# First layernorm's normalise step moved from ScalarE to GpSimd for batches 1 to 7, with the output projections, V projections and residual steps re-timed around the shared `misc` PSUM bank

A Trainium2 kernel in raw Bass, reviewed for correctness before it was run.

## The reference

~~~python
import numpy as np
import jax
import jax.numpy as jnp
def _softmax(x, axis=-1):
    return jax.nn.softmax(x, axis=axis)
def _gelu(x):
    return jax.nn.gelu(x, approximate=True)
def _silu(x):
    return jax.nn.silu(x)
def _sigmoid(x):
    return jax.nn.sigmoid(x)
def _layernorm(x, axis=-1, eps=1e-05):
    m = jnp.mean(x, axis=axis, keepdims=True)
    v = jnp.var(x, axis=axis, keepdims=True)
    return (x - m) / jnp.sqrt(v + eps)
def _scatter_add(tgt, idx, src, axis=0):
    return tgt.at[idx].add(src)
def _segment_sum(src, seg, n):
    return jax.ops.segment_sum(src, seg, n)
kernel_name = 'mk_adj_ffn_d1_adj_r2_a26942'
def setup_inputs(seed: int=0):
    np.random.seed(seed)
    _w = jnp.asarray
    def _rec_inputs():
        import jax
        import jax.numpy as jnp
        _gk = jax.random.key(seed)
        x = -0.0005207 + 1.001 * jax.random.normal(jax.random.fold_in(_gk, 1), (8, 1024, 128), jnp.float32)
        _a = jax.random.bernoulli(jax.random.fold_in(_gk, 2), 0.0078125, (1024, 1024))
        adj = _a.astype(jnp.int32)
        return (x, adj)
    x, adj = _rec_inputs()
    def _L0_gnn_setup():
        import jax, jax.numpy as jnp
        import numpy as np
        import math
        CHUNK = 128
        NUM_HEADS = 4
        EPS = 1e-05
        key = jax.random.key(seed)
        ks = jax.random.split(key, 12)
        B, N, F = (4, 1024, 128)
        x = jax.random.normal(ks[0], (B, N, F), dtype=jnp.float32)
        adj_matrix = jax.random.randint(ks[1], (N, N), 0, 2, dtype=jnp.int32)
        s = 1.0 / math.sqrt(F)
        Wq = jax.random.normal(ks[2], (F, F), dtype=jnp.float32) * s
        bq = jnp.zeros((F,), dtype=jnp.float32)
        Wk = jax.random.normal(ks[3], (F, F), dtype=jnp.float32) * s
        bk = jnp.zeros((F,), dtype=jnp.float32)
        Wv = jax.random.normal(ks[4], (F, F), dtype=jnp.float32) * s
        bv = jnp.zeros((F,), dtype=jnp.float32)
        Wo = jax.random.normal(ks[5], (F, F), dtype=jnp.float32) * s
        bo = jnp.zeros((F,), dtype=jnp.float32)
        gamma = jnp.ones((F,), dtype=jnp.float32)
        beta = jnp.zeros((F,), dtype=jnp.float32)
        return {'x': x, 'adj_matrix': adj_matrix, 'Wq': Wq, 'bq': bq, 'Wk': Wk, 'bk': bk, 'Wv': Wv, 'bv': bv, 'Wo': Wo, 'bo': bo, 'gamma': gamma, 'beta': beta}
    _L0_gnn_all = _L0_gnn_setup()
    _L0_gnn_in = {k: v for k, v in _L0_gnn_all.items() if k in ('Wq', 'bq', 'Wk', 'bk', 'Wv', 'bv', 'Wo', 'bo', 'gamma', 'beta')}
    del _L0_gnn_all
    def _L0_ffn_setup():
        import jax, jax.numpy as jnp
        import numpy as np
        D_MODEL = 128
        EXPERT_DIM = 256
        NUM_EXPERTS = 8
        TOP_K = 2
        SEQ_LEN = 1024
        BATCH = 2
        key = jax.random.key(seed)
        ks = jax.random.split(key, 8)
        s = 0.02
        x = jax.random.normal(ks[0], (SEQ_LEN, BATCH, D_MODEL), dtype=jnp.float32)
        Wg = jax.random.normal(ks[1], (D_MODEL, NUM_EXPERTS), dtype=jnp.float32) * s
        bg = jax.random.normal(ks[2], (NUM_EXPERTS,), dtype=jnp.float32) * s
        bias = jnp.zeros((NUM_EXPERTS,), dtype=jnp.float32)
        W1 = jax.random.normal(ks[3], (NUM_EXPERTS, D_MODEL, EXPERT_DIM), dtype=jnp.float32) * s
        b1 = jax.random.normal(ks[4], (NUM_EXPERTS, EXPERT_DIM), dtype=jnp.float32) * s
        W2 = jax.random.normal(ks[5], (NUM_EXPERTS, EXPERT_DIM, D_MODEL), dtype=jnp.float32) * s
        b2 = jax.random.normal(ks[6], (NUM_EXPERTS, D_MODEL), dtype=jnp.float32) * s
        return {'x': x, 'Wg': Wg, 'bg': bg, 'bias': bias, 'W1': W1, 'b1': b1, 'W2': W2, 'b2': b2}
    _L0_ffn_all = _L0_ffn_setup()
    _L0_ffn_in = {k: v for k, v in _L0_ffn_all.items() if k in ('Wg', 'bg', 'bias', 'W1', 'b1', 'W2', 'b2')}
    del _L0_ffn_all
    return {'x': x, 'adj': adj, 'L0_gnn_Wq': _L0_gnn_in['Wq'], 'L0_gnn_bq': _L0_gnn_in['bq'], 'L0_gnn_Wk': _L0_gnn_in['Wk'], 'L0_gnn_bk': _L0_gnn_in['bk'], 'L0_gnn_Wv': _L0_gnn_in['Wv'], 'L0_gnn_bv': _L0_gnn_in['bv'], 'L0_gnn_Wo': _L0_gnn_in['Wo'], 'L0_gnn_bo': _L0_gnn_in['bo'], 'L0_gnn_gamma': _L0_gnn_in['gamma'], 'L0_gnn_beta': _L0_gnn_in['beta'], 'L0_ffn_Wg': _L0_ffn_in['Wg'], 'L0_ffn_bg': _L0_ffn_in['bg'], 'L0_ffn_bias': _L0_ffn_in['bias'], 'L0_ffn_W1': _L0_ffn_in['W1'], 'L0_ffn_b1': _L0_ffn_in['b1'], 'L0_ffn_W2': _L0_ffn_in['W2'], 'L0_ffn_b2': _L0_ffn_in['b2']}
def reference(x, adj, L0_gnn_Wq, L0_gnn_bq, L0_gnn_Wk, L0_gnn_bk, L0_gnn_Wv, L0_gnn_bv, L0_gnn_Wo, L0_gnn_bo, L0_gnn_gamma, L0_gnn_beta, L0_ffn_Wg, L0_ffn_bg, L0_ffn_bias, L0_ffn_W1, L0_ffn_b1, L0_ffn_W2, L0_ffn_b2):
    import jax
    import jax.numpy as jnp
    def _L0_gnn_ref(x, adj_matrix, Wq, bq, Wk, bk, Wv, bv, Wo, bo, gamma, beta):
        import jax, jax.numpy as jnp
        import numpy as np
        import math
        CHUNK = 128
        NUM_HEADS = 4
        EPS = 1e-05
        B, N, Fin = x.shape
        H = NUM_HEADS
        Dout = Wq.shape[0]
        Dh = Dout // H
        Nc = N // CHUNK
        q = (x @ Wq.T + bq).reshape(B, N, H, Dh).transpose(0, 2, 1, 3)
        k = (x @ Wk.T + bk).reshape(B, N, H, Dh).transpose(0, 2, 1, 3)
        v = (x @ Wv.T + bv).reshape(B, N, H, Dh).transpose(0, 2, 1, 3)
        kc = k.reshape(B, H, Nc, CHUNK, Dh)
        vc = v.reshape(B, H, Nc, CHUNK, Dh)
        scores = jnp.einsum('bhnd,bhjcd->bhnjc', q, kc) / jnp.sqrt(jnp.asarray(Dh, dtype=q.dtype))
        scores = jnp.clip(scores, -10.0, 10.0)
        mask = adj_matrix.reshape(N, Nc, CHUNK)[None, None]
        scores = jnp.where(mask == 0, jnp.asarray(-10.0, scores.dtype), scores)
        attn = jax.nn.softmax(scores, axis=-1)
        ctx = jnp.einsum('bhnjc,bhjcd->bhnd', attn, vc)
        ctx = ctx.transpose(0, 2, 1, 3).reshape(B, N, Dout)
        out = ctx @ Wo.T + bo
        out = out + x
        mu = jnp.mean(out, axis=-1, keepdims=True)
        var = jnp.mean(jnp.square(out - mu), axis=-1, keepdims=True)
        out = (out - mu) * jax.lax.rsqrt(var + EPS) * gamma + beta
        return out
    def _L0_ffn_ref(x, Wg, bg, bias, W1, b1, W2, b2):
        import jax, jax.numpy as jnp
        import numpy as np
        D_MODEL = 128
        EXPERT_DIM = 256
        NUM_EXPERTS = 8
        TOP_K = 2
        SEQ_LEN = 1024
        BATCH = 2
        x_flat = x.reshape(-1, D_MODEL)
        gate_logits = x_flat @ Wg + bg + bias
        topk_vals, topk_idx = jax.lax.top_k(gate_logits, TOP_K)
        topk_w = jax.nn.softmax(topk_vals, axis=-1)
        combine = (jax.nn.one_hot(topk_idx, NUM_EXPERTS, dtype=x.dtype) * topk_w[..., None]).sum(axis=1)
        h = jax.nn.relu(jnp.einsum('td,edh->teh', x_flat, W1) + b1)
        y = jnp.einsum('teh,ehd->ted', h, W2) + b2
        out = jnp.einsum('ted,te->td', y, combine)
        return out.reshape(x.shape)
    x = x + _L0_gnn_ref(_layernorm(x, axis=-1), adj, L0_gnn_Wq, L0_gnn_bq, L0_gnn_Wk, L0_gnn_bk, L0_gnn_Wv, L0_gnn_bv, L0_gnn_Wo, L0_gnn_bo, L0_gnn_gamma, L0_gnn_beta)
    x = x + _L0_ffn_ref(_layernorm(x, axis=-1), L0_ffn_Wg, L0_ffn_bg, L0_ffn_bias, L0_ffn_W1, L0_ffn_b1, L0_ffn_W2, L0_ffn_b2)
    return x
_drawn_inputs = setup_inputs
def setup_inputs(seed=0):
    import zlib
    import numpy as np
    out = dict(_drawn_inputs(seed))
    spreads = {'L0_gnn_bq': (0.0, 0.603),
     'L0_gnn_bk': (0.0, 2.0),
     'L0_gnn_bv': (0.0, 0.1),
     'L0_gnn_bo': (0.0, 0.324),
     'L0_gnn_gamma': (1.0, 0.2),
     'L0_gnn_beta': (0.0, 0.1),
     'L0_ffn_bias': (0.0, 0.454)}
    factors = {'L0_ffn_Wg': 2.889,
     'L0_ffn_bg': 8.0,
     'L0_ffn_W1': 3.173,
     'L0_ffn_b1': 29.873,
     'L0_ffn_b2': 6.49}
    for name, (base, spread) in spreads.items():
        noise = np.random.default_rng([zlib.crc32(name.encode()), seed]).standard_normal(out[name].shape)
        drawn = base * np.exp(spread * noise) if base else spread * noise
        out[name] = jnp.asarray(drawn.astype(out[name].dtype))
    for name, factor in factors.items():
        out[name] = (out[name] * factor).astype(out[name].dtype)
    return out
~~~

## The kernel before

This version passed the check below.

Parts that the change does not touch are left out, as marked.

~~~python
from contextlib import ExitStack
import numpy as np
import concourse.bass as bass
from concourse import mybir
F32 = mybir.dt.float32
F32R = mybir.dt.float32r
BF16 = mybir.dt.bfloat16
I32 = mybir.dt.int32
ALU = mybir.AluOpType
ACT = mybir.ActivationFunctionType
AX = mybir.AxisListType
P = 128
B, N, D = 8, 1024, 128
H = 4
DH = D // H
TB = N // P
TILES = B * TB
QC = 512
NQ = N // QC
G = NQ * TB
E, HID = 8, 256
HC = HID // P
CH = B * N // QC
TC = QC // P
EPS = 1e-5
LOW = float(np.exp(np.float32(-10.0)))
HIGH = float(np.exp(np.float32(10.0)))
QK_PIECES = ((0, 0), (1, 0), (1, 1), (0, 1))
EXP_LN_SET = "natural_log_exp_and_others"
SCALE = float(DH) ** -0.5
STACK_DMAS = 2 * H * 4
FW_DMAS = 8
STQ_DMAS = H * 4
BEFORE_EXP = 14
TOP_STEPS = 22
# ... lines 36 to 38 left out
ADDS = G - NQ
def adds_to(g):
    return g - g // TB
def build(nc, t):
    ctx = ExitStack()
    with ctx:
        def sb(name, shape, dt=F32, where=ctx):
            return where.enter_context(nc.sbuf_tensor(name, shape, dt))
        def sem(name):
            return ctx.enter_context(nc.semaphore(name))
# ... lines 49 to 121 left out
        sc = [ctx.enter_context(nc.psum_tensor(f"scores{i}", [P, 2, QC], F32)) for i in range(2)]
        pctx = [ctx.enter_context(nc.psum_tensor(f"pctx{i}", [P, QC], F32)) for i in range(2)]
        pden = ctx.enter_context(nc.psum_tensor("pden", [P, QC], F32))
        misc = ctx.enter_context(nc.psum_tensor("misc", [P, QC], F32))
        mask_banks = [sc[i][:, k, :].bitcast(BF16) for i in range(2) for k in range(2)]
        s_x0, s_x, s_adj, s_w, s_fw = (sem(f"s_{n}_loaded") for n in ("x0", "x", "adj", "w", "fw"))
        s_stk = [sem(f"s_stack{i}") for i in range(2)]
        s_stq = [sem(f"s_stack_q_end{i}") for i in range(2)]
        s_id0, s_id = sem("s_id0"), sem("s_ident")
        s_wT, s_wTe = sem("s_wT"), sem("s_wT_copied")
        s_bo, s_boe = sem("s_bo"), sem("s_bo_ready")
        s_a01, s_mT, s_mk = sem("s_adj01"), sem("s_maskT"), sem("s_bound")
        s_st1, s_r1, s_xn, s_xb = sem("s_stats1"), sem("s_rstd1"), sem("s_xn"), sem("s_xn_bo")
        s_T, s_Te = sem("s_xT"), sem("s_xT_copied")
        s_QK, s_hi, s_lo = sem("s_qk"), sem("s_qk_biased"), sem("s_parts")
        s_upper = sem("s_upper_part")
        s_V, s_Ve = sem("s_v"), sem("s_v_copied")
        s_S, s_e, s_p, s_U = sem("s_scores"), sem("s_exp"), sem("s_probs"), sem("s_pctx")
        s_den, s_ln, s_R, s_pc, s_add = (sem(f"s_{n}") for n in ("pden", "lnden", "rden", "part_ctx", "ctxs"))
        s_O, s_res = sem("s_oproj"), sem("s_res")
        s_st2, s_r2, s_ln2, s_x1 = sem("s_stats2"), sem("s_rstd2"), sem("s_ln2"), sem("s_x1")
        s_c1, s_c2 = sem("s_tile_stats1"), sem("s_tile_stats2")
        s_pick, s_r8 = sem("s_pick"), sem("s_rank8")
        s_wp = sem("s_weight_parts")
        s_c3, s_st3, s_r3, s_x2 = sem("s_tile_stats3"), sem("s_stats3"), sem("s_rstd3"), sem("s_x2")
        s_x2T, s_x2s, s_x2h, s_x2l = (sem(f"s_{n}") for n in ("x2T", "x2T_copied", "x2_upper", "x2_parts"))
        s_g, s_top, s_d2 = sem("s_gates"), sem("s_top2_steps"), sem("s_exp_difference")
        s_cTT, s_cT, s_cb = sem("s_combT"), sem("s_combT_copied"), sem("s_weight_spread")
        s_up, s_relu, s_m, s_hh = (sem(f"s_{n}") for n in ("up", "relu", "weighted", "hidden_upper"))
        s_hl = [sem(f"s_hidden_lower{k}") for k in range(HC)]
        s_dn, s_ye, s_oT, s_oa, s_o = (sem(f"s_{n}") for n in ("down", "y_copied", "y_turned", "y_added", "out"))
        block = ctx.enter_context(nc.Block())
        def in_pairs(eng, count, body):
# ... lines 155 to 171 left out
        def _(sp):
            xv = t["x"].rearrange("b (n p) d -> p (b n) d", p=P)
            sp.dma_start(xall[:, 0:TB, :], xv[:, 0:TB, :]).then_inc(s_x0, 16)
            for n, w in enumerate("qkvo"):
                sp.dma_start(wraw[:, n, :], t[f"L0_gnn_W{w}"]).then_inc(s_w, 16)
# ... lines 177 to 180 left out
            sp.dma_start(adj_in, t["adj"].rearrange("(j p) k -> p j k", p=P)).then_inc(s_adj, 16)
            sp.dma_start(xall[:, TB:, :], xv[:, TB:, :]).then_inc(s_x, 16)
            def stacks(p, half, par):
                if not (isinstance(p, int) and p < 2):
                    sp.wait_ge(s_S, (p - 1) * (H * G))
                for n, cols, pieces, done in ((0, slice(0, QC), 1, s_stk), (1, slice(0, N), 3, s_stk),
                                              (0, slice(QC, N), 4, s_stq)):
                    for lower, written in enumerate((s_upper, s_lo)):
                        sp.wait_ge(written, p * 4 + pieces)
                        for g in ((lower, lower + 2) if n else (2 * lower, 2 * lower + 1)):
                            for h in range(H):
                                sp.dma_start(stack[par][n][DH * g:DH * (g + 1), h, cols].bitcast(F32),
                                             parts[n][lower][DH * h:DH * (h + 1), cols].bitcast(F32))\
                                    .then_inc(done[par], 16)
            def batch(b, half, par):
                if not last(b):
                    stacks(b + 1, half + (1 if par else 0), 1 - par)
                    return
                sp.wait_ge(s_stk[par], B // 2 * (16 * STACK_DMAS))
                sp.wait_ge(s_Ve, B * 2)
                sp.wait_ge(s_xb, B * 2)
                sp.dma_start(w1_raw[:, :, :, :].rearrange("p e c d -> p e (c d)"),
                             t["L0_ffn_W1"].rearrange("e d f -> d e f")).then_inc(s_fw, 16)
# ... lines 204 to 216 left out
            with sp.Fori(0, CH) as c:
                sp.wait_ge(s_oa, c + 1)
                sp.dma_start(ov[:, bass.ts(c, TC), :], xall[:, bass.ts(c, TC), :]).then_inc(s_o, 16)
            sp.wait_ge(s_o, CH * 16)
        @block.gpsimd
        def _(pool):
# ... lines 223 to 228 left out
                pool.affine_select(out=m[:, :], in_=m[:, :], compare_op=ALU.not_equal, fill=1.0, base=0,
                                   pattern=[[-1, P]], channel_multiplier=1).then_inc(s_id, 1)
            def rstd_of(mv, rstd, shift, done, k):
                pool.tensor_scalar(mv[:, :, 1], mv[:, :, 1], 1.0, EPS, ALU.mult, ALU.add)
                pool.tensor_scalar(mv[:, :, 0], mv[:, :, 0], -1.0, 0.0, ALU.mult, ALU.add).then_inc(done, 1)
                pool.wait_ge(done, k * 3 + 1)
                pool.tensor_tensor(rstd[:, :], mv[:, :, 1], neghalf[:, 0:mv.shape[1]], ALU.pow).then_inc(done, 1)
                pool.wait_ge(done, k * 3 + 2)
                pool.tensor_tensor(shift[:, :], mv[:, :, 0], rstd[:, :], ALU.mult).then_inc(done, 1)
            def rstd1_of(p):
                wait_apart(pool, s_st1, p + 1)
                rstd_of(mv1[:, :, :], rstd1, shift1, s_r1, p)
            def x_beta(p):
                wait_apart(pool, s_xn, p * 4 + 4)
                xb = xall[:, bass.ts(p, TB), :]
                pool.tensor_tensor(xb, xb, beta[:, :].unsqueeze(1).to_broadcast([P, TB, D]), ALU.add)\
                    .then_inc(s_xb, 1)
            def xn_bias(p, par):
                if not (isinstance(p, int) and p < 2):
                    pool.wait_ge(s_res, p * 2 - 2)
                pool.tensor_tensor(xnb[par][:, :, :], xn[:, :, :],
                                   bo_all[:, :].unsqueeze(1).to_broadcast([P, TB, D]), ALU.add).then_inc(s_xb, 1)
            def split(p, n):
                wait_apart(pool, s_hi, p * 4 + n + 1)
                which, c = QK_PIECES[n]
                upper, lower = (part[:, QC * c:QC * (c + 1)] for part in parts[which])
                pool.tensor_scalar(upper, lower.bitcast(F32), 1.0, 0.0, ALU.mult, ALU.add).then_inc(s_upper, 1)
                wait_apart(pool, s_upper, p * 4 + n + 1)
                pool.tensor_tensor(lower, lower.bitcast(F32), upper.bitcast(F32), ALU.subtract).then_inc(s_lo, 1)
            def norm2(b, qc, step):
                k = b * NQ + qc
                if step == 0:
                    wait_apart(pool, s_st2, k + 1)
                    rstd_of(mv2[:, qc, :, :], rstd2, shift2, s_r2, k)
                elif step == 1:
                    wait_apart(pool, s_r2, k * 3 + 3)
                    for n in range(TC):
# ... lines 266 to 268 left out
                elif step == 2:
                    wait_apart(pool, s_ln2, k * 2 + 1)
                    pool.tensor_tensor(res[qc][:, :, :], res[qc][:, :, :],
                                       gamma[:, :].unsqueeze(1).to_broadcast([P, TC, D]), ALU.mult).then_inc(s_ln2, 1)
                else:
                    wait_apart(pool, s_ln2, k * 2 + 2)
                    xq = xall[:, bass.ds(b * TB + qc * TC, TC), :]
                    pool.tensor_tensor(xq, xq, res[qc][:, :, :], ALU.add).then_inc(s_x1, 1)
            def add_context(b, g):
                if g % TB == 0:
# ... lines 279 to 282 left out
                pool.tensor_tensor(ctxs[g // TB][:, :], ctxs[g // TB][:, :], part_ctx[(adds_to(g) - 1) % 2][:, :],
                                   ALU.add).then_inc(s_add, 1)
            def into_parts(raw, parts, n):
                upper, lower = parts
                pool.tensor_scalar(upper, raw, 1.0, 0.0, ALU.mult, ALU.add).then_inc(s_wp, 1)
                pool.wait_ge(s_wp, 2 * n + 1)
                pool.tensor_tensor(lower, raw, upper.bitcast(F32), ALU.subtract).then_inc(s_wp, 1)
            def weight_parts(n):
# ... lines 291 to 295 left out
                into_parts(raw[:, experts, :, :], [part[:, experts, :, :] for part in w], n)
            def pick_rows(step):
                if step == 0:
                    pool.memset(pick_raw[:, :, :], 0.0).then_inc(s_pick, 1)
                elif step < 3:
                    pool.wait_ge(s_pick, step)
                    pool.affine_select(out=pick_raw[:, :, :], in_=pick_raw[:, :, :], compare_op=ALU.not_equal,
                                       fill=1.0, base=-E * (step - 1), pattern=[[-1, E], [0, P]],
                                       channel_multiplier=1).then_inc(s_pick, 1)
                else:
                    pool.wait_ge(s_pick, 3)
                    pool.tensor_scalar(pick[:, :, :], pick_raw[:, :, :], 1.0, 0.0, ALU.mult, ALU.add)\
                        .then_inc(s_pick, 1)
            def norm3(p):
                if not first(p):
                    pool.wait_ge(s_x2, p)
                wait_apart(pool, s_st3, p + 1)
                rstd_of(mv3[:, :, :], rstd3, shift3, s_r3, p)
            def batch(b, half, par):
                for g in range(G):
                    if g == 2 and not last(b):
                        rstd1_of(b + 1)
                    if g in (8, 9, 10, 11) and not last(b):
                        split(b + 1, g - 8)
                    if g >= 2:
                        add_context(b, g - 2)
                    elif not first(b):
                        add_context(b - 1, G - 2 + g)
                    if not first(b) and g in (0, 1, 3, 4):
                        norm2(b - 1, 0, (0, 1, 3, 4).index(g))
                    if not last(b):
                        if g == 6:
                            x_beta(b + 1)
                        if g == 7:
                            xn_bias(b + 1, 1 - par)
                    if not first(b) and g in (10, 12, 13, 14):
                        norm2(b - 1, 1, (10, 12, 13, 14).index(g))
                    if last(b):
                        if 3 <= g < 11:
                            weight_parts(g - 3)
                        if g == 11:
                            into_parts(b2_raw[:, :], [part[:, :] for part in b2], TB)
# ... lines 338 to 349 left out
            def x2_parts(p, j, lower):
                if not lower:
                    wait_apart(pool, s_x2s, p + 1)
                    if not (isinstance(p, int) and p < 2):
                        wait_apart(pool, s_up, p * E - E)
                    pool.tensor_scalar(x2p[j][0][:, :], x2s[:, :], 1.0, 0.0, ALU.mult, ALU.add).then_inc(s_x2h, 1)
                else:
                    wait_apart(pool, s_x2h, p + 1)
                    pool.tensor_tensor(x2p[j][1][:, :], x2s[:, :], x2p[j][0][:, :].bitcast(F32), ALU.subtract)\
                        .then_inc(s_x2l, 1)
            def lower_hidden(c, e):
# ... lines 361 to 363 left out
                pool.tensor_tensor(hid[e % 2][1][:, 0, :], act_m[e % 2][:, 0, :], hid[e % 2][0][:, 0, :].bitcast(F32),
                                   ALU.subtract).then_inc(s_hl[0], 1)
            def chunk(c, half, par):
                for e in range(E):
                    if e >= 1:
# ... lines 369 to 382 left out
            for n in range(4):
                norm2(B - 1, 0, n)
            chunks(pool, chunk)
            lower_hidden(CH - 1, E - 1)
        @block.tensor
        def _(pe):
# ... lines 389 to 394 left out
            pe.matmul(misc[:, 0:D], rden[0][:, 0:P], wT[3][:, :], start=True, stop=True).then_inc(s_bo, 1)
            def mask():
                pe.wait_ge(s_a01, 1)
                for k in range(TB):
                    if k >= 4:
                        pe.wait_ge(s_mk, k - 3)
                    for j in range(TB):
                        q = pe.transpose(mask_banks[k % 4][:, P * j:P * (j + 1)],
                                         adj01[j // 4][:, j % 4, P * k:P * (k + 1)], identb[:, :])
                    q.then_inc(s_mT, 1)
                pe.wait_ge(s_mk, TB)
            def transposes(p, c):
                pe.wait_ge(s_xn, p * 4 + 2 * (c + 1))
                if c == 0:
                    if isinstance(p, int) and p == 0:
                        pe.wait_ge(s_boe, 1)
                    elif isinstance(p, int) and p == 1:
                        pe.wait_ge(s_Ve, 2)
                    else:
                        pe.wait_ge(s_res, p * 2 - 2)
                else:
                    pe.wait_ge(s_Te, p * 2 + 1)
                for n in range(4):
                    q = pe.transpose(misc[:, P * n:P * (n + 1)], xn[:, 4 * c + n, :], ident[:, :])
                q.then_inc(s_T, 1)
            def qk(p, n):
                if n == 0:
                    pe.wait_ge(s_Te, p * 2 + 2)
                else:
                    pe.wait_ge(s_hi, p * 4 + n)
                which, c = QK_PIECES[n]
                pe.matmul(misc[:, :], wT[which][:, :], xT[:, QC * c:QC * (c + 1)],
                          start=True, stop=True).then_inc(s_QK, 1)
            def vproj(p, c):
                if c == 0:
                    pe.wait_ge(s_hi, p * 4 + 4)
                else:
                    pe.wait_ge(s_Ve, p * 2 + 1)
                for n in range(4):
                    tile = 4 * c + n
                    q = pe.matmul(misc[:, P * n:P * (n + 1)], xT[:, P * tile:P * (tile + 1)], wT[2][:, :],
                                  start=True, stop=True)
                q.then_inc(s_V, 1)
            def oproj(b, qc, ahead):
                pe.wait_ge(s_add, b * ADDS + adds_to(TB * qc + TB - 1))
                if qc == 0:
                    if ahead:
                        pe.wait_ge(s_Ve, b * 2 + 4)
                    else:
                        pe.wait_ge(s_res, b * 2)
                else:
                    pe.wait_ge(s_res, b * 2 + 1)
                    if last(b):
                        pe.wait_ge(s_cT, 1)
                for n in range(TC):
                    q = pe.matmul(misc[:, P * n:P * (n + 1)], ctxs[qc][:, P * n:P * (n + 1)], wT[3][:, :],
                                  start=True, stop=True)
                q.then_inc(s_O, 1)
            def scores(b, half, par, g, h):
                qc, kt = g // TB, g % TB
                if g == 0 and h == 0:
                    pe.wait_ge(s_stk[par], half * (16 * STACK_DMAS) + 16 * STACK_DMAS)
                if g == TB and h == 0:
                    pe.wait_ge(s_stq[par], half * (16 * STQ_DMAS) + 16 * STQ_DMAS)
                if not (first(b) and g == 0):
                    pe.wait_ge(s_p, b * (H * G) + H * (g - 1) + h + 1)
                pe.matmul(sc[h // 2][:, h % 2, :], stack[par][1][:, h, P * kt:P * (kt + 1)],
                          stack[par][0][:, h, QC * qc:QC * (qc + 1)], start=True, stop=True).then_inc(s_S, 1)
            def context(b, par, g):
                kt = g % TB
                if g == 0:
                    pe.wait_ge(s_Ve, b * 2 + 2)
                if not (first(b) and g < 2):
                    pe.wait_ge(s_pc, b * G + g - 1)
# ... lines 469 to 480 left out
            def turn_x2(p):
                pe.wait_ge(s_x2, p + 1)
                if first(p):
                    pe.wait_ge(s_res, B * NQ - 1)
                else:
                    pe.wait_ge(s_cT, p)
                    pe.wait_ge(s_res, B * NQ)
                for n in range(TC):
                    q = pe.transpose(misc[:, P * n:P * (n + 1)], x2[:, n, :], ident[:, :])
# ... lines 490 to 498 left out
            def batch(b, half, par):
                for g in range(G):
                    scores(b, half, par, g, 0)
                    scores(b, half, par, g, 1)
                    if g >= 2:
                        context(b, par, g - 2)
                    elif not first(b):
                        context(b - 1, 1 - par, G - 2 + g)
                    scores(b, half, par, g, 2)
                    scores(b, half, par, g, 3)
                    if g >= 1:
                        sums(b, g - 1)
                    elif not first(b):
                        sums(b - 1, G - 1)
                    if not last(b):
                        if g in (5, 6):
                            transposes(b + 1, g - 5)
                        if g in (7, 8, 9, 10):
                            qk(b + 1, g - 7)
                        if g in (11, 12):
                            vproj(b + 1, g - 11)
                    if g == 3 and not first(b):
                        oproj(b - 1, 1, False)
                    if g == 13:
                        oproj(b, 0, not last(b))
                    if g == 14 and last(b):
                        turn_x2(0)
                    if g == 15 and last(b):
                        gates(0)
            for c in range(2):
                transposes(0, c)
            for n in range(4):
                qk(0, n)
            for c in range(2):
                vproj(0, c)
            mask()
            batches(pe, batch)
# ... lines 536 to 545 left out
            def turn_y(c, p):
# ... lines 547 to 549 left out
                else:
                    pe.wait_ge(s_cT, CH)
                for n in range(TC):
                    q = pe.transpose(misc[:, P * n:P * (n + 1)], ysb[:, P * n:P * (n + 1)], ident[:, :])
# ... lines 554 to 564 left out
            def spread_weight(c, par, e):
                if e == 0:
                    pe.wait_ge(s_cT, c + 1)
                if not (first(c) and e < 2):
                    pe.wait_ge(s_m, c * (E * HC) + HC * (e - 1))
                pe.matmul(pctx[e % 2][:, :], pick[:, e, :], combT[par][:, :], start=True, stop=True).then_inc(s_cb, 1)
            def down(c, par, e):
                if e == 0:
                    if not first(c):
                        pe.wait_ge(s_ye, c)
                    for part in b2:
                        pe.matmul(pden[:, :], part[:, :], combT[par][:, :], start=(part is b2[0]), stop=False)
                hi, lo = hid[e % 2]
                pe.wait_ge(s_hh, c * (E * HC) + HC * (e + 1))
                for w in range(2):
                    for k in range(HC):
                        pe.matmul(pden[:, :], w2[w][:, e, k, :], hi[:, k, :], start=False, stop=False)
                for k in range(HC):
                    pe.wait_ge(s_hl[k], c * E + e + 1)
                    q = pe.matmul(pden[:, :], w2[0][:, e, k, :], lo[:, k, :], start=False,
                                  stop=(e == E - 1 and k == HC - 1))
                q.then_inc(s_dn, 1)
            def chunk(c, half, par):
                for e in range(E):
                    up(c, par, e)
                    if e > 0:
                        spread_weight(c, par, e)
                    if e >= 2:
                        down(c, par, e - 2)
                    elif not first(c):
                        down(c - 1, 1 - par, E - 2 + e)
                    if e == 0:
                        spread_weight(c, par, e)
                    if e == 1 and first(c):
                        oproj(B - 1, 1, False)
                    if not at_end(c):
                        if e == 2:
                            turn_x2(c + 1)
                        if e == 3:
                            gates(c + 1)
                    if e == 4 and not first(c):
                        turn_y(c - 1, None if at_end(c) else c + 1)
                    if e == 7 and not at_end(c):
                        turn_comb(c + 1)
            turn_comb(0)
            pe.wait_ge(s_wp, 18)
            pe.wait_ge(s_pick, 4)
            chunks(pe, chunk)
            down(CH - 1, 1, E - 2)
            down(CH - 1, 1, E - 1)
            pe.wait_ge(s_oa, CH - 1)
            turn_y(CH - 1, None)
        @block.scalar
        def _(act):
            def norm(p, k):
                if k == 0:
                    act.wait_ge(s_r1, p * 3 + 3)
                    if not first(p):
                        act.wait_ge(s_T, p * 2)
                        act.wait_ge(s_xb, p * 2)
                for n in (2 * k, 2 * k + 1):
                    q = act.activation(xn[:, n, :], xall[:, bass.ds(p * TB + n, 1), :], ACT.Identity,
                                       scale=rstd1[:, n:n + 1], bias=shift1[:, n:n + 1])
                q.then_inc(s_xn, 1)
            def copies(p, c):
                act.wait_ge(s_T, p * 2 + c + 1)
                act.activation(xT[:, QC * c:QC * (c + 1)], misc[:, :], ACT.Copy).then_inc(s_Te, 1)
            def hi(p, half, par, n):
                act.wait_ge(s_QK, p * 4 + n + 1)
                if n == 0 and not first(p):
                    for done, dmas in ((s_stk, STACK_DMAS), (s_stq, STQ_DMAS)):
                        act.wait_ge(done[1 - par], half * (16 * dmas) + (16 * dmas if par else 0))
                which, c = QK_PIECES[n]
                act.activation(parts[which][1][:, QC * c:QC * (c + 1)].bitcast(F32), misc[:, :],
                               ACT.Identity, bias=small[:, which:which + 1]).then_inc(s_hi, 1)
            def vcopy(p, par, c):
                act.wait_ge(s_V, p * 2 + c + 1)
                act.activation(v[par][:, 4 * c:4 * c + 4, :], misc[:, :].rearrange("p (n d) -> p n d", n=4),
                               ACT.Copy).then_inc(s_Ve, 1)
            def exp(b, g, h):
                act.wait_ge(s_S, b * (H * G) + H * g + h + 1)
# ... lines 646 to 655 left out
                    act.wait_ge(s_pc, b * G + g - 1)
                act.activation(rden[g % 2][:, :], lnden[:, :], ACT.Exp, scale=-1.0).then_inc(s_R, 1)
            def copy_x2(p):
                act.wait_ge(s_x2T, p + 1)
                if not first(p):
                    act.wait_ge(s_g, p)
                    act.wait_ge(s_x2l, p)
                act.activation(x2s[:, :], misc[:, :], ACT.Copy).then_inc(s_x2s, 1)
            def batch(b, half, par):
                for g in range(G):
                    if not last(b):
                        p, phalf, ppar = b + 1, half + (1 if par else 0), 1 - par
                        if g == 6:
                            norm(p, 3)
                        if g in (6, 7):
                            copies(p, g - 6)
                        if g in (8, 9, 10, 11):
                            hi(p, phalf, ppar, g - 8)
                        if g in (12, 13):
                            vcopy(p, ppar, g - 12)
                    if last(b) and g == 15:
                        copy_x2(0)
                    for h in range(H):
                        exp(b, g, h)
                        if h == 1 and g >= 2:
                            one_over_sums(b, g - 2)
                        elif h == 1 and not first(b):
                            one_over_sums(b - 1, G - 2 + g)
                    if not last(b) and g in (3, 4, 5):
                        norm(b + 1, g - 3)
                    if g >= 1:
                        ln_sums(b, g - 1)
                    elif not first(b):
                        ln_sums(b - 1, G - 1)
            act.preload_act_table_set(EXP_LN_SET)
            for k in range(4):
                norm(0, k)
            act.wait_ge(s_w, 160)
            for c in range(2):
                copies(0, c)
            for n in range(4):
                hi(0, 0, 0, n)
            for c in range(2):
                vcopy(0, 0, c)
            batches(act, batch)
            one_over_sums(B - 1, G - 2)
            ln_sums(B - 1, G - 1)
            one_over_sums(B - 1, G - 1)
            def exp_difference(p):
                act.wait_ge(s_top, p * TOP_STEPS + BEFORE_EXP)
                act.activation(top[:, 4, :], top[:, 3, :], ACT.Exp).then_inc(s_d2, 1)
            def copy_comb(p, j):
                act.wait_ge(s_cTT, p + 1)
                if not (isinstance(p, int) and p < 2):
                    act.wait_ge(s_cb, p * E - E)
                act.activation(combT[j][:, :], misc[0:2 * E, :], ACT.Copy).then_inc(s_cT, 1)
            def copy_y(c):
                act.wait_ge(s_dn, c * E + E)
# ... lines 714 to 723 left out
            def upper_hidden(c, e):
                if not (first(c) and e < 2):
                    act.wait_ge(s_dn, c * E + e - 1)
                for k in range(HC):
                    act.wait_ge(s_m, c * (E * HC) + HC * e + k + 1)
                    act.activation(hid[e % 2][0][:, k, :], act_m[e % 2][:, k, :], ACT.Copy).then_inc(s_hh, 1)
            def chunk(c, half, par):
                for e in range(E):
                    if e == 2 and not first(c):
# ... lines 733 to 752 left out
        def _(dve):
            def stats1(p, half):
                if half == 0 and not first(p):
                    dve.wait_ge(s_r1, p * 3)
                for n in range(half * TC, half * TC + TC):
                    q = dve.bn_stats(st1[:, n, :], xall[:, bass.ds(p * TB + n, 1), :])
# ... lines 759 to 774 left out
            def normalise(b, g):
# ... lines 776 to 781 left out
                else:
                    if not (first(b) and adds_to(g) <= 2):
                        dve.wait_ge(s_add, b * ADDS + adds_to(g) - 2)
                    out = part_ctx[(adds_to(g) - 1) % 2]
                dve.tensor_tensor(out[:, :], pctx[g % 2][:, :], rden[g % 2][:, :], ALU.mult).then_inc(s_pc, 1)
            def residual(b, par, qc):
                k = b * 2 + qc
                dve.wait_ge(s_O, k + 1)
                dve.wait_ge(s_xb, b * 2 + 2)
                if not first(b):
                    dve.wait_ge(s_x1, k - 1)
                dve.tensor_tensor(res[qc][:, :, :], misc[:, :].rearrange("p (n d) -> p n d", n=TC),
                                  xnb[par][:, TC * qc:TC * (qc + 1), :], ALU.add).then_inc(s_res, 1)
            def stats2(b, qc, step):
                k = b * 2 + qc
                if step == 0:
                    wait_apart(dve, s_res, k + 1)
                    for n in range(TC):
                        q = dve.bn_stats(st2[:, qc, n, :], res[qc][:, n, :])
# ... lines 801 to 806 left out
            def stats3(p):
                dve.wait_ge(s_x1, 1 if first(p) else 2 if isinstance(p, int) and p == 1 else B * NQ)
                if not first(p):
                    dve.wait_ge(s_r3, p * 3)
# ... lines 811 to 830 left out
            def top2(p, i):
# ... lines 832 to 856 left out
                elif i == BEFORE_EXP:
                    dve.wait_ge(s_d2, p + 1)
                    q = dve.tensor_scalar(top[:, 5, :], top[:, 4, :], 1.0, None, ALU.add)
                elif i == BEFORE_EXP + 1:
                    q = dve.reciprocal(top[:, 5, :], top[:, 5, :])
                elif i == BEFORE_EXP + 2:
                    q = dve.tensor_tensor(top[:, 4, :], top[:, 4, :], top[:, 5, :], ALU.mult)
                elif i == BEFORE_EXP + 3:
                    q = dve.tensor_tensor(one1[:, :, :], one1[:, :, :], per_expert(top[:, 5, :]), ALU.mult)
                elif i == BEFORE_EXP + 4:
                    q = dve.tensor_tensor(one2[:, :, :], one2[:, :, :], per_expert(top[:, 4, :]), ALU.mult)
                elif i == BEFORE_EXP + 5:
                    q = dve.tensor_tensor(eq[:, :, :], one1[:, :, :], one2[:, :, :], ALU.add)
                elif i == BEFORE_EXP + 6:
                    if not first(p):
                        dve.wait_ge(s_cTT, p)
                    q = dve.tensor_scalar(comb2[:, :, 0:E].bitcast(F32R), eq[:, :, :], 1.0, None, ALU.mult)
                else:
                    q = dve.tensor_tensor(comb2[:, :, E:], eq[:, :, :], comb2[:, :, 0:E], ALU.subtract)
                q.then_inc(s_top, 1)
            def batch(b, half, par):
                for g in range(G):
                    if g == 2 and not last(b):
                        aggregate1(b + 1)
                    if g == 4 and not first(b):
                        residual(b - 1, 1 - par, 1)
                    if g == 14:
                        residual(b, par, 0)
                    probabilities(b, g)
                    if g >= 2:
                        normalise(b, g - 2)
                    elif not first(b):
                        normalise(b - 1, G - 2 + g)
                    if g in (0, 1) and not last(b):
                        if first(b) and g == 0:
                            dve.wait_ge(s_x, 16)
                        stats1(b + 1, g)
                    if g in (8, 9) and not first(b):
                        stats2(b - 1, 1, g - 8)
                    if g in (14, 15):
                        stats2(b, 0, g - 14)
                    if last(b):
                        if g == 10:
                            stats3(0)
                            aggregate3(0)
                        if g == 13:
                            norm3(0)
            for e in range(E):
                q = dve.memset(rank8[:, e:e + 1], float(E - e))
            q.then_inc(s_r8, 1)
            dve.wait_ge(s_r8, 1)
            dve.wait_ge(s_x0, 16)
            stats1(0, 0)
# ... lines 910 to 912 left out
            dve.wait_ge(s_id0, 4)
            dve.tensor_scalar(rden[0][:, 0:P], ones[:, 0:1].to_broadcast([P, P]), small[:, 2:3], float(TB), ALU.mult, ALU.mult)\
                .then_inc(s_wTe, 1)
            dve.wait_ge(s_wT, 1)
# ... lines 917 to 919 left out
            dve.wait_ge(s_bo, 1)
            dve.tensor_tensor(bo_all[:, :], misc[:, 0:D], bo_row[:, :], ALU.add).then_inc(s_boe, 1)
            dve.wait_ge(s_adj, 16)
            for j in range(TB):
# ... lines 924 to 926 left out
            for k in range(TB):
                dve.wait_ge(s_mT, k + 1)
                dve.tensor_scalar(bound[:, k, :], mask_banks[k % 4], HIGH, LOW, ALU.mult, ALU.max).then_inc(s_mk, 1)
            dve.wait_ge(s_mk, TB)
            batches(dve, batch)
# ... lines 932 to 953 left out
            def add_y(c):
                dve.wait_ge(s_oT, c + 1)
                tiles = xall[:, bass.ds(c * TC, TC), :]
                dve.tensor_tensor(tiles, misc[:, :].rearrange("p (n d) -> p n d", n=TC), tiles, ALU.add)\
                    .then_inc(s_oa, 1)
            def chunk(c, half, par):
                def steps(e, place):
                    if (e, place) in TOP2_AT and not at_end(c):
# ... lines 962 to 989 left out
INPUTS = ["x", "adj"] + [f"L0_gnn_{n}" for n in ("Wq", "bq", "Wk", "bk", "Wv", "bv", "Wo", "bo", "gamma", "beta")] \
    + [f"L0_ffn_{n}" for n in ("Wg", "bg", "bias", "W1", "b1", "W2", "b2")]
def kernel(**inputs):
# ... lines 993 to 996 left out
    for name in INPUTS:
        a = np.ascontiguousarray(inputs[name])
        arrays[f"in_{name}"] = a
        tensors[name] = nc.dram_tensor(f"in_{name}", a.shape, mybir.dt.from_np(a.dtype), kind="ExternalInput").ap()
    tensors["out"] = nc.dram_tensor("out_dram", (B, N, D), F32, kind="ExternalOutput").ap()
# ... lines 1002 to 1005 left out
~~~

## The change

The change takes the per-batch normalisation `xn = x * rstd + shift` off the ScalarE queue, which is busy with exponentials. GpSimd does it for batches 1 to 7 as two half-tile multiplies and two half-tile adds, and ScalarE keeps only batch 0. The output projection of a batch's first half now runs before the next batch's V projection, and the second half's projection runs one step earlier in the next batch. The residual adds and second-norm statistics move with them, and the waits that pass `misc` from user to user are rewritten for the new order.

~~~diff
--- before.py
+++ after.py
@@ -131,8 +131,9 @@
         s_wT, s_wTe = sem("s_wT"), sem("s_wT_copied")
         s_bo, s_boe = sem("s_bo"), sem("s_bo_ready")
         s_a01, s_mT, s_mk = sem("s_adj01"), sem("s_maskT"), sem("s_bound")
         s_st1, s_r1, s_xn, s_xb = sem("s_stats1"), sem("s_rstd1"), sem("s_xn"), sem("s_xn_bo")
+        s_n1 = sem("s_x_scaled")
         s_T, s_Te = sem("s_xT"), sem("s_xT_copied")
         s_QK, s_hi, s_lo = sem("s_qk"), sem("s_qk_biased"), sem("s_parts")
         s_upper = sem("s_upper_part")
         s_V, s_Ve = sem("s_v"), sem("s_v_copied")
@@ -237,10 +238,25 @@
                 pool.tensor_tensor(shift[:, :], mv[:, :, 0], rstd[:, :], ALU.mult).then_inc(done, 1)
             def rstd1_of(p):
                 wait_apart(pool, s_st1, p + 1)
                 rstd_of(mv1[:, :, :], rstd1, shift1, s_r1, p)
+            def norm1(p, step):
+                half = slice(TC * (step % 2), TC * (step % 2) + TC)
+                if step == 0:
+                    pool.wait_ge(s_T, p * 2)
+                    pool.wait_ge(s_xb, p * 2)
+                    wait_apart(pool, s_r1, p * 3 + 3)
+                if step < 2:
+                    pool.tensor_tensor(xn[:, half, :], xall[:, bass.ds(p * TB + TC * step, TC), :],
+                                       rstd1[:, half].unsqueeze(2).to_broadcast([P, TC, D]), ALU.mult)\
+                        .then_inc(s_n1, 1)
+                else:
+                    wait_apart(pool, s_n1, p * 2 + step - 3)
+                    pool.tensor_tensor(xn[:, half, :], xn[:, half, :],
+                                       shift1[:, half].unsqueeze(2).to_broadcast([P, TC, D]), ALU.add)\
+                        .then_inc(s_xn, 1)
             def x_beta(p):
-                wait_apart(pool, s_xn, p * 4 + 4)
+                wait_apart(pool, s_xn, p * 2 + 2)
                 xb = xall[:, bass.ts(p, TB), :]
                 pool.tensor_tensor(xb, xb, beta[:, :].unsqueeze(1).to_broadcast([P, TB, D]), ALU.add)\
                     .then_inc(s_xb, 1)
             def xn_bias(p, par):
@@ -320,10 +336,14 @@
                     if g >= 2:
                         add_context(b, g - 2)
                     elif not first(b):
                         add_context(b - 1, G - 2 + g)
-                    if not first(b) and g in (0, 1, 3, 4):
-                        norm2(b - 1, 0, (0, 1, 3, 4).index(g))
+                    if not last(b) and g in (3, 4):
+                        for step in ((0, 1) if g == 3 else (2, 3)):
+                            norm1(b + 1, step)
+                    if not first(b):
+                        for step in {0: (0,), 1: (1,), 5: (2, 3)}.get(g, ()):
+                            norm2(b - 1, 0, step)
                     if not last(b):
                         if g == 6:
                             x_beta(b + 1)
                         if g == 7:
@@ -403,9 +423,9 @@
                                          adj01[j // 4][:, j % 4, P * k:P * (k + 1)], identb[:, :])
                     q.then_inc(s_mT, 1)
                 pe.wait_ge(s_mk, TB)
             def transposes(p, c):
-                pe.wait_ge(s_xn, p * 4 + 2 * (c + 1))
+                pe.wait_ge(s_xn, p * 2 + c + 1)
                 if c == 0:
                     if isinstance(p, int) and p == 0:
                         pe.wait_ge(s_boe, 1)
                     elif isinstance(p, int) and p == 1:
@@ -425,28 +445,30 @@
                 which, c = QK_PIECES[n]
                 pe.matmul(misc[:, :], wT[which][:, :], xT[:, QC * c:QC * (c + 1)],
                           start=True, stop=True).then_inc(s_QK, 1)
             def vproj(p, c):
-                if c == 0:
-                    pe.wait_ge(s_hi, p * 4 + 4)
-                else:
+                if c == 1:
                     pe.wait_ge(s_Ve, p * 2 + 1)
+                elif first(p):
+                    pe.wait_ge(s_hi, 4)
+                else:
+                    pe.wait_ge(s_res, p * 2 - 1)
                 for n in range(4):
                     tile = 4 * c + n
                     q = pe.matmul(misc[:, P * n:P * (n + 1)], xT[:, P * tile:P * (tile + 1)], wT[2][:, :],
                                   start=True, stop=True)
                 q.then_inc(s_V, 1)
-            def oproj(b, qc, ahead):
+            def oproj(b, qc):
                 pe.wait_ge(s_add, b * ADDS + adds_to(TB * qc + TB - 1))
-                if qc == 0:
-                    if ahead:
-                        pe.wait_ge(s_Ve, b * 2 + 4)
-                    else:
-                        pe.wait_ge(s_res, b * 2)
+                if qc == 0 and not last(b):
+                    pe.wait_ge(s_hi, b * 4 + 8)
+                elif qc == 0:
+                    pe.wait_ge(s_res, b * 2)
+                elif not last(b):
+                    pe.wait_ge(s_Ve, b * 2 + 4)
                 else:
                     pe.wait_ge(s_res, b * 2 + 1)
-                    if last(b):
-                        pe.wait_ge(s_cT, 1)
+                    pe.wait_ge(s_cT, 1)
                 for n in range(TC):
                     q = pe.matmul(misc[:, P * n:P * (n + 1)], ctxs[qc][:, P * n:P * (n + 1)], wT[3][:, :],
                                   start=True, stop=True)
                 q.then_inc(s_O, 1)
@@ -514,14 +536,14 @@
                         if g in (5, 6):
                             transposes(b + 1, g - 5)
                         if g in (7, 8, 9, 10):
                             qk(b + 1, g - 7)
-                        if g in (11, 12):
-                            vproj(b + 1, g - 11)
-                    if g == 3 and not first(b):
-                        oproj(b - 1, 1, False)
-                    if g == 13:
-                        oproj(b, 0, not last(b))
+                        if g in (12, 13):
+                            vproj(b + 1, g - 12)
+                    if g == 2 and not first(b):
+                        oproj(b - 1, 1)
+                    if g == 11:
+                        oproj(b, 0)
                     if g == 14 and last(b):
                         turn_x2(0)
                     if g == 15 and last(b):
                         gates(0)
@@ -595,9 +617,9 @@
                         down(c - 1, 1 - par, E - 2 + e)
                     if e == 0:
                         spread_weight(c, par, e)
                     if e == 1 and first(c):
-                        oproj(B - 1, 1, False)
+                        oproj(B - 1, 1)
                     if not at_end(c):
                         if e == 2:
                             turn_x2(c + 1)
                         if e == 3:
@@ -615,16 +637,12 @@
             pe.wait_ge(s_oa, CH - 1)
             turn_y(CH - 1, None)
         @block.scalar
         def _(act):
-            def norm(p, k):
-                if k == 0:
-                    act.wait_ge(s_r1, p * 3 + 3)
-                    if not first(p):
-                        act.wait_ge(s_T, p * 2)
-                        act.wait_ge(s_xb, p * 2)
-                for n in (2 * k, 2 * k + 1):
-                    q = act.activation(xn[:, n, :], xall[:, bass.ds(p * TB + n, 1), :], ACT.Identity,
+            def norm_first(half):
+                act.wait_ge(s_r1, 3)
+                for n in range(TC * half, TC * half + TC):
+                    q = act.activation(xn[:, n, :], xall[:, n, :], ACT.Identity,
                                        scale=rstd1[:, n:n + 1], bias=shift1[:, n:n + 1])
                 q.then_inc(s_xn, 1)
             def copies(p, c):
                 act.wait_ge(s_T, p * 2 + c + 1)
@@ -664,33 +682,29 @@
             def batch(b, half, par):
                 for g in range(G):
                     if not last(b):
                         p, phalf, ppar = b + 1, half + (1 if par else 0), 1 - par
-                        if g == 6:
-                            norm(p, 3)
                         if g in (6, 7):
                             copies(p, g - 6)
                         if g in (8, 9, 10, 11):
                             hi(p, phalf, ppar, g - 8)
-                        if g in (12, 13):
-                            vcopy(p, ppar, g - 12)
+                        if g in (13, 14):
+                            vcopy(p, ppar, g - 13)
                     if last(b) and g == 15:
                         copy_x2(0)
                     for h in range(H):
                         exp(b, g, h)
                         if h == 1 and g >= 2:
                             one_over_sums(b, g - 2)
                         elif h == 1 and not first(b):
                             one_over_sums(b - 1, G - 2 + g)
-                    if not last(b) and g in (3, 4, 5):
-                        norm(b + 1, g - 3)
                     if g >= 1:
                         ln_sums(b, g - 1)
                     elif not first(b):
                         ln_sums(b - 1, G - 1)
             act.preload_act_table_set(EXP_LN_SET)
-            for k in range(4):
-                norm(0, k)
+            for half in range(2):
+                norm_first(half)
             act.wait_ge(s_w, 160)
             for c in range(2):
                 copies(0, c)
             for n in range(4):
@@ -877,11 +891,11 @@
             def batch(b, half, par):
                 for g in range(G):
                     if g == 2 and not last(b):
                         aggregate1(b + 1)
-                    if g == 4 and not first(b):
+                    if g == 3 and not first(b):
                         residual(b - 1, 1 - par, 1)
-                    if g == 14:
+                    if g == 12:
                         residual(b, par, 0)
                     probabilities(b, g)
                     if g >= 2:
                         normalise(b, g - 2)
@@ -892,10 +906,10 @@
                             dve.wait_ge(s_x, 16)
                         stats1(b + 1, g)
                     if g in (8, 9) and not first(b):
                         stats2(b - 1, 1, g - 8)
-                    if g in (14, 15):
-                        stats2(b, 0, g - 14)
+                    if g in (13, 14):
+                        stats2(b, 0, g - 13)
                     if last(b):
                         if g == 10:
                             stats3(0)
                             aggregate3(0)
~~~

## The check

The check is the build for the chip, then a run in the instruction-level simulator with its race detector on. The run must end, and the outputs must be finite and agree with the reference within bounds. The ways it can end:

A. it passes
B. a data race: two accesses to the same memory (SBUF, PSUM or DRAM) that nothing orders, a PSUM bank conflict among them
C. a semaphore race: a wait that different increments can meet, or an increment or clear that is not ordered with a wait and can change what the wait sees
D. deadlock or hang: instructions wait on each other for ever, whether the build finds the cycle, the simulator stops, or the run times out
E. NaN or inf turns up in an output or on the way
F. wrong values: finite, but they differ from the reference by more than the check allows
G. a read of memory that was never written or still holds another tile's data, or an access out of bounds
H. the build refuses the kernel: no space, an operand or instruction that the hardware rules do not allow, or a check of the builder such as low-precision accumulation
I. the chip stops the program with an error

## The review, before the run

Lines left out of the listing are taken to be consistent with the version that passed.

**`s_xn` counts.** There were four increments per batch and now there are two. `norm_first` gives two for batch 0, and `norm1` steps 2 and 3 give two for each later p. The waits were rescaled: `transposes` uses `p * 2 + c + 1` and `x_beta` uses `p * 2 + 2`. Two engines now increment `s_xn`. Pool's `x_beta(0)` waits for 2 before Pool's first increment, so the two sets are ordered.

**`s_n1`.** It gets two increments per p, starting at p=1. Step 2 needs 2(p-1)+1 = 2p-1 and step 3 needs 2p. The wait `p * 2 + step - 3` gives exactly these, and both increments come from Pool in order.

**`xn` reuse.** Step 0 waits `s_T >= 2p` (PE finished transposing p-1) and `s_xb >= 2p` (`x_beta` and `xn_bias` of p-1 done). The slices `TC * (step % 2)` and `p * TB + TC * step` cover tiles 0–3 and 4–7, ending at 64 for p=7. Safe.

**`rstd1`, `shift1`, `xall`.** Step 0 waits `s_r1 >= 3p+3`, which includes the shift. The DMA into `xall` is ordered through DVE's `s_x` wait and `s_st1`. `x_beta` overwrites `xall` only after steps 2 and 3, which themselves waited for steps 0 and 1. `rstd1_of(p+1)` follows that same `x_beta` wait.

**`misc` bank.** This is the least trusted place. The order in batch b is now:
- g=2, `oproj(b-1,1)`: the last reader was `vcopy(b,1)`, count 2b+2. The wait `b*2+4` evaluated at b-1 is 2b+2. Good.
- g=5, `transposes(b+1,0)`: waits `s_res >= 2b`, which is `residual(b-1,1)`. For p=1 it waits `s_Ve >= 2`. Good.
- g=6 to 10: unchanged chain through `s_Te` and `s_hi`.
- g=11, `oproj(b,0)`: waits `s_hi >= 4b+8`, the fourth piece of b+1. In batch 7 it waits `s_res >= 14`, `residual(6,1)`. Good.
- g=12, `vproj(b+1,0)`: waits `s_res >= 2p-1 = 2b+1`, `residual(b,0)`. The prologue keeps `s_hi >= 4`.
- g=13, `vproj(b+1,1)`: waits for the first V copy.
- Tail: `turn_x2(0)` still waits for 15, and `oproj(7,1)` still waits for 15 and `s_cT`.

**Deadlock.**
- DVE g=3 waits for PE g=2. PE waits for Pool's `add_context(b-1,15)` at g=1, which needs DVE g=1.
- DVE g=12 waits for PE g=11. PE waits for Pool g=9 (seven adds) and ACT's `hi` at g=11, which needs PE g=10.
- PE g=12 then waits for DVE's residual, placed ahead of `probabilities(b,12)`.
- ACT g=13 and g=14 wait for PE g=12 and g=13.
- Transposes at PE g=5 need Pool g=4, which needs normalise at DVE g=4.
- Every edge points to an earlier step, or to an earlier place in the same step.

**Residual and second norm.** `residual(b,0)` needs `s_x1 >= 2b-1`, reached at Pool g=5, well before DVE g=12. That wait also protects `res[0]` and `mv2[:, 0]` before the earlier `stats2`. `norm2` steps 2 and 3 in one g still wait on `s_ln2` between them. `xn_bias` at g=7 needs `s_res >= 2b`, met at DVE g=3.

**Lost ordering.** For batches 1 to 7 ACT no longer waits on `s_r1` or `s_xb`, but its remaining writes have their own waits. The expert-weight loads still wait `s_xb >= 16`, after the last `norm1`, and `s_Ve >= 16`.

**Hardware rules and numerics.** All `norm1` operands are in SBUF, so the PSUM page's ban on GpSimd access is respected. The GPSIMD page warns that consecutive Pool instructions do not synchronise the cores. Here each core stays on its own partitions, and the read after write has a semaphore anyway. Splitting the affine into multiply and add costs one extra fp32 rounding.

What is left is an unseen wait on the old `s_xn` scale, or a builder objection to the innermost broadcast.

A 88%, B 4%, C 2%, D 3%, E 0.5%, F 1%, G 0.5%, H 1%, I 0%

Forecast: A

## The result

The version passed the check.

## Which parts matter

Each of these was run through the same check:

- the change without its part at lines 324 to 432 (from `if not first(b) and g in (0, 1, 3, 4):`) of the kernel before: deadlocked ("DeadlockException: Deadlock detected! / simulate(): machine quiescent with 37 timeline(s) still parked — deadlock: /   core 0 I-1419: parked on SemWait { wait: SyncWait { sync_type: semaphore, id: 120, ant_name: Some("s_xn"), wait_mode: sem_ge_imm, wait_value: Some(4), wait_reg: None }, receive_overhead_ns: 12 }")

## Why

**The `s_xn` scale.** Both sides of the count changed together. The increments fell from four per batch to two: `norm_first` gives two for batch 0, and `norm1` steps 2 and 3 give two for each later p. The waits became `pe.wait_ge(s_xn, p * 2 + c + 1)` and `wait_apart(pool, s_xn, p * 2 + 2)`.

The run without the part at lines 324 to 432 decides this place. It restored `pe.wait_ge(s_xn, p * 4 + 2 * (c + 1))` while ScalarE still gave two increments. `transposes(0, 1)` then needs 4, and the printed message shows a wait parked on `s_xn` at 4.

In code order, PE's `transposes(0, 1)` stands ahead of `qk(0, n)`, `mask()` and `batches(pe, batch)`. The only earlier increments are the two from `norm_first`, so this is a count that never arrives, with batch work queued behind it. That part also holds the `norm1` calls and the new `vproj` wait. Since the run stopped this early, it says nothing about those two separately.

**`xn` in place.** GpSimd writes a half with the multiply, then reads and rewrites it with the add. `wait_apart(pool, s_n1, p * 2 + step - 3)` asks for 2p-1 and 2p, the two multiplies of p when p starts at 1. Overwriting the previous batch's `xn` is held back by `pool.wait_ge(s_T, p * 2)` for PE and `pool.wait_ge(s_xb, p * 2)` for `xn_bias`.

**The `misc` bank.** Each new user waits for the last reader of the one before:
- `oproj(b, 0)` at g=11 waits `s_hi` at `b * 4 + 8`, the fourth `hi` of b+1. In batch 7, which has no b+1, it waits `s_res` at 14, `residual` of batch 6's second half.
- `vproj(b + 1, 0)` at g=12 waits `s_res` at `p * 2 - 1` = 2b+1, which is `residual(b, par, 0)`.
- `oproj(b - 1, 1)` at g=2 waits `s_Ve` at 2b+2, the second V copy of batch b.
- `transposes(b + 1, 0)` at g=5 waits `s_res` at 2b, or `s_Ve` at 2 when p is 1.

Had `vproj` kept `s_hi` at `p * 4 + 4`, it could overwrite the projection before the residual read it. Had `oproj(b, 0)` at g=11 kept `s_Ve` at `b * 2 + 4`, it would wait for copies of a `vproj` that stands later in PE's own queue. Neither was tested: the run with a part left out did restore the old `vproj` wait, but it stopped before any `vproj`.

**The residual's move to g=12.** PE's `vproj(b + 1, 0)` at g=12 waits for `residual(b, par, 0)`, which DVE now issues ahead of `probabilities(b, 12)`. PE has by then issued all scores of g=12, and those of g=13 come after. Had the residual stayed at g=14, DVE would need the exponentials of g=13 first. Those need scores that stand behind PE's waiting `vproj`, so the two would stop each other (not run).

**The second norm.** Moving `norm2(b - 1, 0)` steps 2 and 3 to g=5 still raises `s_x1` to 2b-1 before `residual(b, par, 0)` asks for it at g=12. `wait_ap​art` calls inside `norm2` keep its steps ordered.

**Not settled.** The pass shows the whole version ends, races nowhere the detector sees, and stays within bounds. No run isolates any of the `misc` waits, the residual's step or `s_n1`. Bodies such as `probabilities` are left out, so their part in these chains is inferred.

## On a chip

The pass leaves open whether the normalise step is any faster on a chip: the Trainium skill, "SBUF — State Buffer", says a DVE instruction with two SBUF inputs contends with a GpSimd instruction that reads SBUF, and `norm1` adds such GpSimd work. The semaphore waits quoted above order the accesses they cover whatever the timing. Nothing shown ran on a chip.

## The review in hindsight

The forecast was right. The deciding steps were the `s_xn` count, taken as increments against waits for both engines, and the walk along `misc` from user to user with the wait value worked out for each. The run with a part left out confirms the first: the old scale on PE with the new increments stops the kernel.

One support was weaker than it needed to be. To order ScalarE's and GpSimd's increments of `s_xn`, the review leaned on `x_beta(0)`, whose call is not printed. The printed line `pool.wait_ge(s_T, p * 2)` closes it directly: at p=1 it needs both transposes of batch 0, and the second of those waits for `s_xn` at 2.

The deadlock paragraph gave the edges and their steps, and they hold against the printed code. Its statement that every edge points backwards still relies on `probabilities` and other bodies that are left out.

## What to carry to other kernels

When work moves to another engine in different-sized pieces, recount every wait on its semaphore: here the wait in `transposes`, left on the old scale, stopped the kernel at batch 0's transposes. When users of one shared PSUM bank are reordered, list them in the new order and check that each waits for the last reader of the one before. One PSUM rule bears directly on the move: GpSimd cannot touch PSUM, so compute work moved there must have no operand in PSUM.
